# A change to a kernel

A Trainium2 kernel in raw Bass. Each change is traced through the code before it is run; then its result is given, and at the end why.

## The inputs

From the reference program:

~~~python
kernel_name = 'mk_macaron_d1_jaxref_r2_6da5e8'
~~~

The reference program's inputs, by name, type and shape:

~~~text
L0_attn_x: float32 [8, 1024, 512]
L0_attn_Wq: float32 [512, 512]
L0_attn_bq: float32 [512]
L0_attn_Wk: float32 [512, 512]
L0_attn_bk: float32 [512]
L0_attn_Wv: float32 [512, 512]
L0_attn_bv: float32 [512]
L0_attn_Wo: float32 [512, 512]
L0_attn_bo: float32 [512]
L0_ffn_w_router: float32 [512, 32]
L0_ffn_w_gate: float32 [32, 512, 512]
L0_ffn_w_up: float32 [32, 512, 512]
L0_ffn_w_down: float32 [32, 512, 512]
~~~

## The kernel

This version passes the check below. Parts that the changes do not touch are left out, as marked.

~~~python
import concourse.bass as bass
from concourse import mybir
from contextlib import ExitStack
F32 = mybir.dt.float32
F32R = mybir.dt.float32r
BF16 = mybir.dt.bfloat16
I32 = mybir.dt.int32
U32 = mybir.dt.uint32
ALU = mybir.AluOpType
ACT = mybir.ActivationFunctionType
AX = mybir.AxisListType
P = 128
B, L, D = 8, 1024, 512
T = B * L
# ... lines 15 to 23 stand in the diff
KF = F // P
TJ = 4
GROUP = TJ * P
NG = T // GROUP
EPS = 1e-5
BANK = 512
def past(count):
    return max(count, 0) if isinstance(count, int) else count
def work_out(eng, *counts):
    for count in counts:
        if not isinstance(count, int):
            eng.compute_val(count)
def rounds(eng, n, body):
    assert n % 2 == 0 and n >= 4
    body(0, 0)
    body(0, 1)
    if n > 4:
        with eng.Fori(1, n // 2 - 1) as i:
            body(i, 0)
            body(i, 1)
    body(n // 2 - 1, 0)
    body(n // 2 - 1, 1)
def after_first(i, par):
    return not isinstance(i, int) or 2 * i + par > 0
def rounds_ahead(eng, n, body):
    def pair(i, more=True):
        body(i, 0, (i, 1), (i + 1, 0) if more else None)
        body(i, 1, (i + 1, 0) if more else None, (i + 1, 1) if more else None)
# ... lines 52 to 55 left out
def rounds_deep(eng, n, body):
    def pair(i, left=2):
        rs = [(i + k // 2, k % 2) if k // 2 <= left else None for k in range(6)]
        body(i, 0, rs[0:5])
        body(i, 1, rs[1:6])
# ... lines 61 to 65 left out
def rounds_by(depth, eng, n, body):
    assert n % depth == 0 and n >= 2 * depth
    for b in range(depth):
        body(0, b, depth)
    with eng.Fori(1, n // depth - 1) as i:
        for b in range(depth):
            body(i, b, depth)
    for b in range(depth):
        body(n // depth - 1, b, depth - 1 - b)
def rounds_out(depth, n, body):
    assert n % depth == 0
    for p in range(n):
        body(p // depth, p % depth, min(n - 1 - p, depth))
class Chain:
    def __init__(self, sem, steps):
        self.sem, self.steps = sem, steps
# ... lines 82 to 89 left out
class Space:
    def __init__(self, nc, name):
        self.nc, self.name, self.ctx, self.sems = nc, name, ExitStack(), []
    def sb(self, name, shape, dt=F32):
        return self.ctx.enter_context(self.nc.sbuf_tensor(f"{self.name}_{name}", shape, dt))
    def ps(self, name, shape, dt=F32):
        return self.ctx.enter_context(self.nc.psum_tensor(f"{self.name}_{name}", shape, dt))
    def bank(self, name, n):
        return self.ps(name, [P, BANK])[:, 0:n]
    def sem(self, name):
        self.sems.append(self.ctx.enter_context(self.nc.semaphore(f"{self.name}_{name}")))
        return self.sems[-1]
    def pair(self, make, name, *a):
        return [make(f"{name}_{i}", *a) for i in range(2)]
    def clear(self):
        nums = sorted(s.num for s in self.sems)
        lo = nums[0]
        for a, b in zip(nums, nums[1:] + [None]):
            if b != a + 1:
                self.nc.all_engine_barrier(sems_to_clear=range(lo, a + 1))
                lo = b
# ... lines 111 to 113 left out
def matmul3(nc, out, lhs, rhs, start, stop):
    nc.tensor.matmul(out, lhs[0], rhs[0], start=start, stop=False)
    nc.tensor.matmul(out, lhs[0], rhs[1], start=False, stop=False)
    return nc.tensor.matmul(out, lhs[1], rhs[0], start=False, stop=stop)
def tiles(ap):
    return ap.rearrange("(j p) n -> p j n", p=P)
def route(nc, name, moved, x_in, wr, cst, base_out, table, attn=None):
    S = Space(nc, name)
    sb, ps, sem = S.sb, S.ps, S.sem
    with S.ctx:
        ident = sb("ident", [P, P])
# ... lines 125 to 127 left out
        iota = sb("iota", [P, E])
        tokf = sb("tokf", [P, TJ])
        wr_sb = sb("wr", [P, KD, E])
        unset = sb("unset", [P, NOSLOT // P, META], I32)
        eps = sb("eps", [P, 1])
        run = sb("run", [P, E], BF16)
        x = S.pair(sb, "x", [P, TJ, D])
        xn = S.pair(sb, "xn", [P, TJ, D])
        base = S.pair(sb, "base", [P, TJ, D])
# ... lines 137 to 147 left out
        shifted = sb("shifted", [P, TJ, E])
        ex = sb("ex", [P, TJ, E])
# ... lines 150 to 161 left out
        tp = S.pair(ps, "tp", [P, KD, P])
        logits = S.bank("logits", TJ * E).rearrange("p (j e) -> p j e", e=E)
        posp = S.bank("posp", TJ * E).rearrange("p (j e) -> p j e", e=E)
        s_const = sem("s_const")
# ... lines 166 to 179 left out
        s_tp = sem("s_tp")
# ... lines 181 to 216 left out
        met = (s_const, 16 * n_const)
# ... lines 218 to 223 left out
        def _(sp):
            if attn:
                sp.dma_start(sums[:, :], sums_in).then_inc(s_sums, 16)
            sp.dma_start(ident[:, :], cst["ident"]).then_inc(s_const, 16)
            sp.dma_start(trif[:, :], cst["tri"]).then_inc(s_const, 16)
            sp.dma_start(iota[:, :], cst["iota"]).then_inc(s_const, 16)
            sp.dma_start(tokf[:, :], cst["tok"]).then_inc(s_const, 16)
            sp.dma_start(wr_sb[:, :, :], wr.rearrange("(k p) e -> p k e", p=P)).then_inc(s_const, 16)
            if attn:
                sp.dma_start(bo_sb[:, :], bo.rearrange("(o n) -> o n", o=1).broadcast_to([P, D])).then_inc(s_const, 16)
                sp.dma_start(wraw[:, :, :], woT.rearrange("(k p) n -> p k n", p=P)).then_inc(s_const, 16)
# ... lines 235 to 237 left out
            def load(i, par):
                sp.wait_ge(s_xn, past(TJ * (2 * i + par - 1)))
                sp.wait_ge(s_base, past(TJ * (2 * i + par - 1)))
                sp.dma_start(x[par][:, :, :], x_ap(x_in, i, par)).then_inc(s_x[par], 16)
            def load_ao(i, par):
                sp.wait_ge(s_ao_lo, past(2 * i + par - 1))
# ... lines 244 to 253 left out
            def step(i, par, ahead):
# ... lines 255 to 284 left out
        def _(pool):
# ... lines 286 to 299 left out
            def scatter(r, par):
# ... lines 301 to 303 left out
                for j in range(TJ):
                    nc.gpsimd.indirect_dma_start(
                        out=table[0:NOSLOT, :], out_offset=bass.IndirectOffsetOnAxis(ap=slot_i[par][:, j:j + 1], axis=0),
                        in_=pay[par][:, j, :], in_offset=None,
                        bounds_check=NOSLOT - 1, oob_is_err=False).then_inc(s_scat[par], 16)
            def step(i, par, ahead):
# ... lines 310 to 325 left out
        def _(act):
# ... lines 327 to 353 left out
            def step(i, par, ahead):
# ... lines 355 to 378 left out
        def _(dve):
# ... lines 380 to 382 left out
            dve.wait_ge(s_const, 16 * n_const)
            dve.wait_ge(s_memset, 5)
            nc.vector.tensor_copy(tri[:, :], trif[:, :]).then_inc(s_setup, 1)
            if attn:
                nc.vector.tensor_copy(wo[0][:, :, :], wraw[:, :, :]).then_inc(s_wo, 1)
                dve.wait_ge(s_wo, 1)
                nc.vector.tensor_tensor(out=wo[1][:, :, :], in0=wraw[:, :, :], in1=wo[0][:, :, :].bitcast(F32),
                                        op=ALU.subtract).then_inc(s_wo, 1)
            def bias(i, par):
                dve.wait_ge(s_x[par], 16 * (i + 1))
                nc.vector.tensor_tensor(out=x[par][:, :, :], in0=x[par][:, :, :],
                                        in1=bo_sb[:, :].unsqueeze(1).broadcast_to([P, TJ, D]),
                                        op=ALU.add).then_inc(s_xb, 1)
            def measure(i, par, js):
# ... lines 397 to 400 left out
                for j in js:
                    n = TJ * r + j
                    if attn:
                        dve.wait_ge(s_op, n + 1)
                        nc.vector.tensor_tensor(out=x[par][:, j, :], in0=x[par][:, j, :], in1=op[j][:, :],
                                                op=ALU.add).then_inc(s_x2, 1)
                        dve.wait_ge(s_x2, n + 1)
                    dve.wait_ge(s_mv, past(n - 1))
                    nc.vector.bn_stats(stats[j % 2][:, :], x[par][:, j, :]).then_inc(s_stats, 1)
                    work_out(dve, n + 1, r, TJ * r)
                    dve.wait_ge(*met)
# ... lines 412 to 415 left out
            def normalise(i, par):
                r = 2 * i + par
                dve.wait_ge(s_std, r + 1)
                dve.wait_ge(s_mv, TJ * (r + 1))
                nc.vector.reciprocal(rstd[:, :], std[:, :]).then_inc(s_rstd, 1)
                nc.vector.tensor_scalar(stdh[:, :], std[:, :], 0.5, None, ALU.add).then_inc(s_stdh, 1)
                dve.wait_ge(s_rstd, r + 1)
                dve.wait_ge(s_tp, past(TJ * r - TJ))
                for j in range(TJ):
                    nc.vector.tensor_scalar(xn[par][:, j, :], x[par][:, j, :], mv[:, j, 0:1], rstd[:, j:j + 1],
                                            ALU.subtract, ALU.mult).then_inc(s_xn, 1)
                dve.wait_ge(s_stdh, r + 1)
                dve.wait_ge(s_base, past(TJ * (r - 1)))
                nc.vector.tensor_scalar(grow[par][:, :], rstd[:, :], 0.5, 1.0, ALU.mult, ALU.add).then_inc(s_lin, 1)
                nc.vector.scalar_tensor_tensor(shift[par][:, :], mv[:, :, 0], -0.5, rstd[:, :],
                                               ALU.mult, ALU.mult).then_inc(s_lin, 1)
                nc.vector.tensor_copy(hold[par][:, :, 0], mv[:, :, 0]).then_inc(s_hold, 1)
                nc.vector.reciprocal(hold[par][:, :, 1], stdh[:, :]).then_inc(s_hold, 1)
            def choose(i, par):
                r = 2 * i + par
                work_out(dve, TJ * (r + 1))
                dve.wait_ge(*met)
# ... lines 438 to 441 left out
                dve.wait_ge(*met)
# ... lines 443 to 445 left out
                nc.vector.tensor_tensor(out=shifted[:, :, :], in0=logits[:, :, :],
                                        in1=top[:, :, 0:1].broadcast_to([P, TJ, E]),
                                        op=ALU.subtract).then_inc(s_shifted, 1)
# ... lines 449 to 453 left out
                nc.vector.tensor_tensor(out=onehot[:, :, :], in0=iota[:, :].unsqueeze(1).broadcast_to([P, TJ, E]),
                                        in1=idxf[:, :].unsqueeze(2).broadcast_to([P, TJ, E]),
                                        op=ALU.is_equal).then_inc(s_onehot, 1)
            def gates(i, par):
                r = 2 * i + par
                dve.wait_ge(s_exp, r + 1)
                pick.link(nc.vector.tensor_reduce(out=den[:, :], in_=ex[:, :, :], axis=AX.X, op=ALU.add))
                pick.link(nc.vector.reciprocal(gate[:, :], den[:, :]))
                dve.wait_ge(s_onehot, r + 1)
                pick.link(nc.vector.tensor_reduce(out=seen[:, :], in_=onehot[:, :, :].rearrange("p j e -> p e j"),
                                                  axis=AX.X, op=ALU.add))
            def slots(i, par):
                r = 2 * i + par
                dve.wait_ge(s_pos, r + 1)
                nc.vector.tensor_tensor(out=run[:, :], in0=run[:, :], in1=seen[:, :], op=ALU.add).then_inc(s_run, 1)
                place.start(dve, r)
                place.link(nc.vector.tensor_tensor(out=picked[:, :, :], in0=posp[:, :, :], in1=onehot[:, :, :],
                                                   op=ALU.mult))
                place.link(nc.vector.tensor_reduce(out=pos[:, :], in_=picked[:, :, :], axis=AX.X, op=ALU.add))
                place.link(nc.vector.tensor_scalar(ok[:, :], pos[:, :], float(C), None, ALU.is_le))
                place.link(nc.vector.scalar_tensor_tensor(slot[:, :], idxf[:, :], float(CP), pos[:, :],
                                                          ALU.mult, ALU.add))
                place.link(nc.vector.scalar_tensor_tensor(slot2[:, :], slot[:, :], -1.0 - NOSLOT, ok[:, :],
                                                          ALU.add, ALU.mult))
                dve.wait_ge(s_scat[par], 16 * TJ * i)
                dve.wait_ge(s_hold, 2 * (r + 1))
                place.link(nc.vector.tensor_scalar(slot_i[par][:, :], slot2[:, :], float(NOSLOT), None, ALU.add))
                place.link(nc.vector.tensor_copy(pay[par][:, :, 0], tokf[:, :]))
                place.link(nc.vector.tensor_scalar(tokf[:, :], tokf[:, :], float(GROUP), None, ALU.add))
                place.link(nc.vector.tensor_copy(pay[par][:, :, 2:4].bitcast(F32), hold[par][:, :, :]))
                nc.vector.scalar_tensor_tensor(pay[par][:, :, 1].bitcast(F32), gate[:, :], 0.5, ok[:, :],
                                               ALU.mult, ALU.mult).then_inc(s_slots, 1)
                work_out(dve, r + 1, r + 1)
                dve.wait_ge(*met)
                dve.wait_ge(s_slots, r + 1)
                dve.wait_ge(s_run, r + 1)
            def step(i, par, ahead):
                if attn and ahead[1]:
                    normalise(*ahead[1])
# ... lines 493 to 501 left out
                else:
# ... lines 503 to 508 left out
                    if ahead[2]:
                        normalise(*ahead[2])
            for par in range(2):
# ... lines 512 to 514 left out
                if not attn or par == 0:
                    normalise(0, par)
            rounds_deep(dve, NG, step)
        @block.tensor
        def _(pe):
            pe.wait_ge(s_const, 16 * n_const)
# ... lines 521 to 524 left out
            def project(i, par, j):
# ... lines 526 to 528 left out
                pe.wait_ge(s_x2, past(n - TJ + 1))
                for k in range(KD):
                    last = matmul3(nc, op[j][:, :], [a[:, k, j * P:(j + 1) * P] for a in ao[par]],
                                   [w[:, k, :] for w in wo], k == 0, k == KD - 1)
                last.then_inc(s_op, 1)
            def turn(i, par, j):
                n = TJ * (2 * i + par) + j
                pe.wait_ge(s_xn, n + 1)
                pe.wait_ge(s_xnT, past(n - 1))
                for k in range(KD):
                    last = nc.tensor.transpose(tp[j % 2][:, k, :], xn[par][:, j, k * P:(k + 1) * P], ident[:, :])
                last.then_inc(s_tp, 1)
            def products(i, par, j):
# ... lines 542 to 545 left out
                for k in range(KD):
                    last = nc.tensor.matmul(logits[:, j, :], xnT[j % 2][:, k, :], wr_sb[:, k, :],
                                            start=k == 0, stop=k == KD - 1)
                last.then_inc(s_logits, 1)
            def positions(i, par):
# ... lines 551 to 554 left out
                for j in range(TJ):
                    nc.tensor.matmul(posp[:, j, :], tri[:, :], onehot[:, j, :], start=True, stop=False)
                    for before in range(j):
                        nc.tensor.matmul(posp[:, j, :], ones[:, :], onehot[:, before, :], start=False, stop=False)
                    last = nc.tensor.matmul(posp[:, j, :], ones[:, :], run[:, :], start=False, stop=True)
                last.then_inc(s_pos, 1)
            def step(i, par, ahead):
                for j in range(TJ + 1):
                    if attn and ahead[2] and j < TJ:
                        project(*ahead[2], j)
                    if ahead[1] and j < TJ:
                        turn(*ahead[1], j)
                    if j == (1 if attn else 0):
                        positions(i, par)
                    if ahead[1] and j > 0:
                        products(*ahead[1], j - 1)
            if attn:
                for par in range(2):
                    for j in range(TJ):
                        project(0, par, j)
            for j in range(TJ + 1):
                if j < TJ:
                    turn(0, 0, j)
                if j > 0:
                    products(0, 0, j - 1)
            rounds_deep(pe, NG, step)
def experts(nc, name, moved, rows, table, wg, wu, wd, cst):
# ... lines 582 to 608 stand in the diff
        s_xh = sem("s_xh")
        s_xl = sem("s_xl")
        s_gu = sem("s_gu")
        s_sg = sem("s_sg")
        s_af = sem("s_af")
        s_ah = sem("s_ah")
        s_al = sem("s_al")
# ... lines 616 to 623 stand in the diff
            return DEPTH * i + b
        def turns(i, b):
# ... lines 626 to 687 stand in the diff
            e, par = number(i, b), b % 2
            act.wait_ge(s_raw[w][par], 16 * (turns(i, b) + 1))
            act.wait_ge(s_gu, past(KF * (e - 1)))
            act.wait_ge(s_y, past(CT * (e - 1)))
            nc.scalar.activation(split[w][par][0][:, :, :], raw[w][par][:, :, :], ACT.Copy).then_inc(s_hi, 1)
        def lo_weight(dve, w, i, b):
            e, par = number(i, b), b % 2
            dve.wait_ge(s_hi, 3 * e + w + 1)
            nc.vector.tensor_tensor(out=split[w][par][1][:, :, :], in0=raw[w][par][:, :, :],
# ... lines 697 to 707 stand in the diff
                for f in range(KF):
                    n = KF * e + f
                    act.wait_ge(s_gu, n + 1)
                    act.wait_ge(s_af, past(n - 1))
                    nc.scalar.activation(sg[f % 2][:, :], gp[f % 2][:, :], ACT.Silu).then_inc(s_sg, 1)
# ... lines 713 to 746 stand in the diff
                for f in range(KF):
# ... lines 748 to 805 stand in the diff
                n = CT * e + c
                if c == 0:
                    pe.wait_ge(s_lo, 3 * e + 3)
                pe.wait_ge(s_yc, past(n - 1))
                for f in range(KF):
# ... lines 811 to 834 stand in the diff
    NB = 4
    NQ = 2 * KD
    NU = NQ // 2
    HALF = HD // 2
    with S.ctx:
        ident = sb("ident", [P, P])
        eps = sb("eps", [P, 1])
        cos = sb("cos", [P, L])
        sin = sb("sin", [P, L])
        w = [S.pair(sb, f"w{m}", [P, KD, D], F32R) for m in range(3)]
        wraw = [sb(f"wraw{m}", [P, KD, D]) for m in range(3)]
        bqk = [sb(f"b{m}", [P, KD]) for m in range(2)]
        bv = sb("bv", [P, D])
        x = S.pair(sb, "x", [P, TJ, D])
        xa = sb("xa", [P, TJ, D])
        stats = S.pair(sb, "stats", [P, 6])
        mv = sb("mv", [P, TJ, 2])
        std = sb("std", [P, TJ])
        rstd = sb("rstd", [P, TJ])
        xT = [S.pair(sb, f"xT{par}", [P, KD, GROUP], F32R) for par in range(2)]
        ac = S.pair(sb, "ac", [P, GROUP])
        as_ = S.pair(sb, "as", [P, GROUP])
        bc = S.pair(sb, "bc", [P, GROUP])
        bs = S.pair(sb, "bs", [P, GROUP])
        qh = [sb(f"qh{t}", [P, GROUP], F32R) for t in range(NB)]
        ql = [sb(f"ql{t}", [P, GROUP], F32R) for t in range(NB)]
        v = [sb(f"v{j}", [P, NH, HD]) for j in range(TJ)]
        tp = S.pair(ps, "tp", [P, KD, P])
        pp = [ps(f"pp{t}", [P, GROUP]) for t in range(NB)]
        vp = S.pair(ps, "vp", [P, D])
        s_ident = sem("s_ident")
        s_const = sem("s_const")
# ... lines 867 to 876 left out
        s_tp = sem("s_tp")
        s_xh = sem("s_xh")
        s_xl = sem("s_xl")
# ... lines 880 to 889 left out
        met = (s_ident, 16)
        N_CONST = 5
        ORDER = (0, 2, 1)
        def rows(ap, i, par):
            return tiles(ap[bass.ds((2 * i + par) * GROUP, GROUP), :])
        @block.sync
        def _(sp):
            def load(i, par):
                sp.wait_ge(s_xa, past(TJ * (2 * i + par - 1)))
                sp.dma_start(x[par][:, :, :], rows(x_in, i, par)).then_inc(s_x[par], 16)
            def store_q(i, par, t):
                sp.wait_ge(s_ql, NQ * (2 * i + par) + t + 1)
                out = (q_out, k_out)[t // KD]
                g, side = t % KD // 2, t % 2
                for part, s in ((0, qh), (1, ql)):
                    rows_of = out[part, bass.ds(i, 1), g * 2 * P:(g + 1) * 2 * P, par * GROUP:(par + 1) * GROUP].rearrange(
                        "o (h e d) q -> e (o h) d q", e=2, d=HALF)
                    sp.dma_start(rows_of[side], s[t % NB][:, :].bitcast(F32)).then_inc(s_q_stored[t % NB], 16)
            def store_v(i, par, j):
                sp.wait_ge(s_v, TJ * (2 * i + par) + j + 1)
                sp.dma_start(v_out[bass.ds(i, 1), :, par * GROUP + j * P:par * GROUP + (j + 1) * P, :].rearrange(
# ... lines 911 to 913 left out
            sp.dma_start(ident[:, :], cst["ident"]).then_inc(s_ident, 16)
            for m in ORDER:
                sp.dma_start(wraw[m][:, :, :], wT[m].rearrange("(k p) n -> p k n", p=P)).then_inc(s_wraw[m], 16)
            for m in range(2):
                sp.dma_start(bqk[m][:, :], bias[m]).then_inc(s_const, 16)
            for dst, src in ((cos, cst["cos"]), (sin, cst["sin"])):
                sp.dma_start(dst[:, :], src).then_inc(s_const, 16)
            sp.dma_start(bv[:, :], bias[2].rearrange("(o n) -> o n", o=1).broadcast_to([P, D])).then_inc(s_const, 16)
            load(0, 1)
            def step(i, par, nxt, far):
# ... lines 924 to 932 left out
            rounds_ahead(sp, NG, step)
            sp.wait_ge(s_const, 16 * N_CONST)
# ... lines 935 to 939 left out
        def _(pool):
            nc.gpsimd.memset(eps[:, :], EPS).then_inc(s_memset, 1)
            def turn(i, par, u):
                n = NU * (2 * i + par) + u
                pool.wait_ge(s_mul, 4 * n + 3)
                nc.gpsimd.tensor_tensor(out=ac[u % 2][:, :], in0=ac[u % 2][:, :], in1=bs[u % 2][:, :],
                                        op=ALU.subtract).then_inc(s_rot, 1)
                pool.wait_ge(s_mul, 4 * n + 4)
                nc.gpsimd.tensor_tensor(out=bc[u % 2][:, :], in0=bc[u % 2][:, :], in1=as_[u % 2][:, :],
                                        op=ALU.add).then_inc(s_rot, 1)
            def lo_q(i, par, t):
# ... lines 951 to 954 left out
                nc.gpsimd.tensor_tensor(out=ql[t % NB][:, :], in0=q[:, :], in1=qh[t % NB][:, :].bitcast(F32),
                                        op=ALU.subtract).then_inc(s_ql, 1)
            def step(i, par, nxt, far):
                for u in range(NU):
                    turn(i, par, u)
# ... lines 960 to 963 left out
        def _(act):
# ... lines 965 to 969 left out
            def hi_w(m):
                act.wait_ge(s_wraw[m], 16)
                nc.scalar.activation(w[m][0][:, :, :], wraw[m][:, :, :], ACT.Copy).then_inc(s_wh, 1)
            def hi_x(i, par, j):
                n = TJ * (2 * i + par) + j
                act.wait_ge(s_tp, n + 1)
                act.wait_ge(s_vp, past(TJ * (2 * i + par - 1)))
                nc.scalar.activation(xT[par][0][:, :, j * P:(j + 1) * P], tp[j % 2][:, :, :],
                                     ACT.Copy).then_inc(s_xh, 1)
            def hi_q(i, par, t):
# ... lines 980 to 983 left out
                nc.scalar.activation(qh[t % NB][:, :], q[:, :], ACT.Copy).then_inc(s_qh, 1)
            def step(i, par, nxt, far):
# ... lines 986 to 1001 left out
        def _(dve):
            dve.wait_ge(s_ident, 16)
            dve.wait_ge(s_memset, 1)
            def lo_w(m):
                dve.wait_ge(s_wh, ORDER.index(m) + 1)
                nc.vector.tensor_tensor(out=w[m][1][:, :, :], in0=wraw[m][:, :, :], in1=w[m][0][:, :, :].bitcast(F32),
                                        op=ALU.subtract).then_inc(s_w, 1)
            def measure(i, par, js):
                r = 2 * i + par
                dve.wait_ge(s_x[par], 16 * (i + 1))
                for j in js:
                    dve.wait_ge(s_mv, past(TJ * r + j - 1))
                    nc.vector.bn_stats(stats[j % 2][:, :], x[par][:, j, :]).then_inc(s_stats, 1)
                for j in js:
                    work_out(dve, TJ * r + j + 1, r, TJ * r)
                    dve.wait_ge(*met)
# ... lines 1018 to 1021 left out
            def normalise(i, par):
                r = 2 * i + par
                dve.wait_ge(s_std, r + 1)
                dve.wait_ge(s_mv, TJ * (r + 1))
                nc.vector.reciprocal(rstd[:, :], std[:, :]).then_inc(s_rstd, 1)
                dve.wait_ge(s_rstd, r + 1)
                dve.wait_ge(s_tp, TJ * r)
                for j in range(TJ):
                    nc.vector.tensor_scalar(xa[:, j, :], x[par][:, j, :], mv[:, j, 0:1], rstd[:, j:j + 1],
                                            ALU.subtract, ALU.mult).then_inc(s_xa, 1)
            def lo_x(i, par, j):
                n = TJ * (2 * i + par) + j
                dve.wait_ge(s_xh, n + 1)
                nc.vector.tensor_tensor(out=xT[par][1][:, :, j * P:(j + 1) * P], in0=tp[j % 2][:, :, :],
                                        in1=xT[par][0][:, :, j * P:(j + 1) * P].bitcast(F32),
                                        op=ALU.subtract).then_inc(s_xl, 1)
            def multiply(i, par, t):
# ... lines 1039 to 1042 left out
                if t % 2 == 0:
                    dve.wait_ge(s_ql, past(n - 2))
                for out, table in ((ac, cos), (as_, sin)) if t % 2 == 0 else ((bs, sin), (bc, cos)):
                    nc.vector.scalar_tensor_tensor(out[u % 2][:, :], pp[t % NB][:, :],
                                                   bqk[t // KD][:, t % KD:t % KD + 1], table[:, pos],
                                                   ALU.add, ALU.mult).then_inc(s_mul, 1)
            def copy_v(i, par, j):
# ... lines 1050 to 1052 left out
                nc.vector.tensor_tensor(out=v[j][:, :, :],
                                        in0=vp[j % 2][:, :].rearrange("p (h d) -> p h d", h=NH),
                                        in1=bv[:, :].rearrange("p (h d) -> p h d", h=NH), op=ALU.add).then_inc(s_v, 1)
            def step(i, par, nxt, far):
# ... lines 1057 to 1082 left out
        def _(pe):
            pe.wait_ge(s_ident, 16)
            def turn(i, par, j):
                n = TJ * (2 * i + par) + j
                pe.wait_ge(s_xa, n + 1)
                pe.wait_ge(s_xl, past(n - 1))
                for k in range(KD):
                    last = nc.tensor.transpose(tp[j % 2][:, k, :], xa[:, j, k * P:(k + 1) * P], ident[:, :])
                last.then_inc(s_tp, 1)
            def project(i, par, t):
# ... lines 1093 to 1097 left out
                for k in range(KD):
                    last = matmul3(nc, pp[t % NB][:, :], [s[:, k, c * P:(c + 1) * P] for s in w[m]],
                                   [s[:, k, :] for s in xT[par]], k == 0, k == KD - 1)
                last.then_inc(s_pp, 1)
            def values(i, par, j):
# ... lines 1103 to 1106 left out
                for k in range(KD):
                    last = matmul3(nc, vp[j % 2][:, :], [s[:, k, j * P:(j + 1) * P] for s in xT[par]],
                                   [s[:, k, :] for s in w[2]], k == 0, k == KD - 1)
                last.then_inc(s_vp, 1)
            def step(i, par, nxt, far):
# ... lines 1112 to 1122 left out
def attention(nc, name, q_in, k_in, v_in, cst, ao_out, sum_out):
    S = Space(nc, name)
    sb, ps, sem = S.sb, S.ps, S.sem
    NP = B * NH // 2
    KT = L // P
    HALF = L // 2
# ... lines 1129 to 1131 left out
    DEPTH = 4
    RING = 4
# ... lines 1134 to 1137 left out
    with S.ctx:
        ident = sb("ident", [P, P])
# ... lines 1140 to 1154 left out
        s_const = sem("s_const")
# ... lines 1156 to 1177 left out
        def ahead(i, b, k):
            return i + (b + k) // DEPTH, (b + k) % DEPTH
        @block.sync
        def _(sp):
            sp.dma_start(ident[:, :], cst["ident"]).then_inc(s_const, 16)
            def load(i, b):
# ... lines 1184 to 1192 left out
                for c in range(2):
                    rows = slice(2 * c * HD, 2 * (c + 1) * HD)
# ... lines 1195 to 1210 left out
            def step(i, b, left):
# ... lines 1212 to 1223 left out
        def _(pool):
# ... lines 1225 to 1230 left out
            def add(p, g, h):
# ... lines 1232 to 1235 left out
            def step(i, b, left):
# ... lines 1237 to 1241 left out
        def _(act):
# ... lines 1243 to 1262 left out
            def step(i, b, left):
                p = DEPTH * i + b
                last = None
                if i + b > 0:
                    k = DEPTH // 2 * i + b // 2 if b % 2 else DEPTH // 2 * i + b // 2 - 1
                    last = p - 1, (b + 1) % 2, k
# ... lines 1269 to 1283 left out
        def _(dve):
            dve.wait_ge(s_const, 16)
            dve.wait_ge(s_memset, 3 + DEPTH)
            def maxima(i, b, qt):
# ... lines 1288 to 1291 left out
                nc.vector.tensor_reduce(out=big[b % 2][:, :, qt, 0], in_=mx[:, :, :, :].rearrange("p h c k -> p h (c k)"),
                                        axis=AX.X, op=ALU.max).then_inc(s_max, 1)
# ... lines 1294 to 1297 left out
            def step(i, b, left):
# ... lines 1299 to 1313 left out
        def _(pe):
            pe.wait_ge(s_const, 16)
            pe.wait_ge(s_memset, 3 + DEPTH)
            def rough(i, b, qt):
# ... lines 1318 to 1321 left out
                for c in range(2):
                    for h in range(2):
                        rows = slice((2 * c + h) * HD, (2 * c + h + 1) * HD)
                        last = nc.tensor.matmul(mx[:, h, c, :], mq[b][rows, qt * P:(qt + 1) * P], mk[b][rows, :],
                                                start=True, stop=True)
                last.then_inc(s_mx, 1)
            def row(i, b):
# ... lines 1329 to 1331 left out
                for t in range(KT // 2):
                    for h in range(2):
                        for c in range(2):
                            last = nc.tensor.matmul(zp[tile(h, c), t * P:(t + 1) * P], big[b % 2][:, h, c * (KT // 2) + t, :],
# ... lines 1336 to 1344 left out
            def products(p, b, kt):
# ... lines 1346 to 1348 left out
                for h in range(2):
                    for c in range(2):
                        last = nc.tensor.matmul(op[tile(h, c), :], v[b][:, kt, h, :], pr[h][kt % RING][:, half(c)],
                                                start=kt == 0, stop=kt == KT - 1)
                last.then_inc(s_v, 1)
            def totals(p, g, left):
# ... lines 1355 to 1359 left out
                for h in range(2):
                    for c in range(2):
                        last = nc.tensor.matmul(zp[tile(h, c), :], ones[:, :], pairsum[h][g % 2][:, half(c)],
                                                start=g == 0, stop=g == NG2 - 1)
                last.then_inc(s_z, 1)
            def step(i, b, left):
                p = DEPTH * i + b
                nxt = ahead(i, b, 1)
# ... lines 1368 to 1403 left out
def macaron(nc, x, wq, bq, wk, bk, wv, bv, wo, bo, w_router, w_gate, w_up, w_down,
            c_ident, c_tri, c_iota, c_tok, c_cos, c_sin, out):
    cst = {"ident": c_ident, "tri": c_tri, "iota": c_iota, "tok": c_tok, "cos": c_cos, "sin": c_sin}
    def dram(name, shape, dt=F32):
        return nc.dram_tensor(name, shape, dt, kind="Internal").ap()
    table = [dram(f"table{n}", [NOSLOT, META], I32) for n in range(2)]
# ... lines 1410 to 1443 left out
    def w(name, turned=False):
# ... lines 1445 to 1469 left out
~~~

## The check

Each version is built for the chip and then run in the instruction-level simulator with its race detector on. The run must end, and the outputs must be finite and agree with the reference within bounds. A version can fail by a data race, a semaphore race, a deadlock, NaN or inf, wrong values, a read of memory that it has not written, or a refusal by the build. The simulator fills memory that was never written with NaN and refuses most reads of bytes that still belong to an earlier tile.

## Change 1, to the kernel above

~~~diff
--- before.py
+++ after.py
@@ -15,9 +15,7 @@
 NH, HD = 16, 32
 E, F = 32, 512
 C = (5 * T + 4 * E - 1) // (4 * E)
-CT = (C + P - 1) // P
-CW = 4 * (-(-C // (4 * CT)))
-CP = CT * CW
+CP = C
 NOSLOT = E * CP
 META = 4
 KD = D // P
@@ -582,27 +580,37 @@
     S = Space(nc, name)
     sb, ps, sem = S.sb, S.ps, S.sem
     DEPTH = 4
+    FULL = C // P
+    REST = C - FULL * P
+    HALF = D // 2
+    XW = FULL * D + HALF
+    CT = FULL + 1
+    KH = KD // 2
     with S.ctx:
         ident = sb("ident", [P, P])
+        side = sb("side", [P, 1])
         raw = [S.pair(sb, f"raw{w}", [P, KD, F]) for w in range(3)]
         split = [[S.pair(sb, f"w{w}_{par}", [P, KD, F], F32R) for par in range(2)] for w in range(3)]
-        meta = [sb(f"meta{b}", [CW, CT, META], I32) for b in range(DEPTH)]
-        xg = [sb(f"xg{b}", [CW, CT, D]) for b in range(DEPTH)]
-        xn = sb("xn", [CW, CT, D])
-        xT = S.pair(sb, "xT", [P, KD, CP], F32R)
-        sg = S.pair(sb, "sg", [P, CP])
-        af = S.pair(sb, "af", [P, CP])
-        aT = S.pair(sb, "aT", [P, KF, CP], F32R)
-        tp = S.pair(S.bank, "tp", CP)
-        gp = S.pair(S.bank, "gp", CP)
-        up = S.pair(S.bank, "up", CP)
-        yp = S.pair(ps, "yp", [CW, D])
+        meta = [sb(f"meta{b}", [P, CT, META], I32) for b in range(DEPTH)]
+        half_i = [sb(f"half_i{b}", [P, 1], I32) for b in range(DEPTH)]
+        xg = [sb(f"xg{b}", [P, XW]) for b in range(DEPTH)]
+        xn = sb("xn", [P, XW])
+        xT = S.pair(sb, "xT", [P, 2, KH, C], F32R)
+        sg = S.pair(sb, "sg", [P, C])
+        af = sb("af", [P, KF, C])
+        aT = S.pair(sb, "aT", [P, KF, FULL * P], F32R)
+        tp = ps("tp", [P, 2, BANK])
+        gp = S.pair(S.bank, "gp", C)
+        up = S.pair(S.bank, "up", C)
+        yp = S.pair(ps, "yp", [P, D])
         s_const = sem("s_const")
+        s_side = sem("s_side")
         s_blank = sem("s_blank")
         s_raw = [S.pair(sem, f"s_raw{w}") for w in range(3)]
         s_hi = sem("s_hi")
         s_lo = sem("s_lo")
         s_meta = [sem(f"s_meta{b}") for b in range(DEPTH)]
+        s_half = sem("s_half")
         s_xg, s_out = moved[0:DEPTH], moved[DEPTH:2 * DEPTH]
         s_xn = sem("s_xn")
         s_tp = sem("s_tp")
@@ -616,8 +624,9 @@
         s_y = sem("s_y")
         s_yc = sem("s_yc")
         block = S.block()
-        met = (s_const, 16)
         weights = [wg, wu, wd]
+        half_rows = rows.rearrange("t (h n) -> (t h) n", h=2)
+        N_META = 3
         def ahead(i, b, k):
             return i + (b + k) // DEPTH, (b + k) % DEPTH
         def number(i, b):
@@ -626,62 +635,88 @@
             return DEPTH // 2 * i + b // 2
         def w_ap(w, e):
             return weights[w][bass.ds(e, 1), :, :].rearrange("o (k p) f -> p (o k) f", p=P)
+        def piece(t, c):
+            return t[:, c * D:(c + 1) * D] if c < FULL else t[:, FULL * D:XW]
+        def chunks(t, m, lo, hi):
+            return t[:, :, m, lo:hi]
+        def turned(m, rest):
+            if rest:
+                return tp[:, 0, FULL * P:(FULL + 1) * P].rearrange("p (h t) -> p h t", h=2)
+            return tp[:, :, 0:FULL * P]
         @block.sync
         def _(sp):
-            sp.dma_start(ident[:, :], cst["ident"]).then_inc(s_const, 16)
-            def load_raw(i, b):
+            def load_raw(i, b, ws):
                 e, par = number(i, b), b % 2
-                for w in range(3):
+                for w in ws:
                     sp.wait_ge(s_hi, past(3 * (e - 2) + w + 1))
                     sp.wait_ge(s_lo, past(3 * (e - 2) + w + 1))
+                    if w == 2:
+                        sp.wait_ge(s_y, past(CT * (e - 1)))
                     sp.dma_start(raw[w][par][:, :, :], w_ap(w, e)).then_inc(s_raw[w][par], 16)
             def load_meta(i, b):
                 sp.wait_ge(s_out[b], 16 * CT * i)
-                sp.dma_start(meta[b][:, :, :], table[bass.ds(number(i, b) * CP, CP), :].rearrange(
-                    "(p c) o -> p c o", p=CW)).then_inc(s_meta[b], 16)
+                e = number(i, b)
+                sp.dma_start(meta[b][:, 0:FULL, :], table[bass.ds(e * CP, FULL * P), :].rearrange(
+                    "(p c) o -> p c o", p=P)).then_inc(s_meta[b], 16)
+                for h in range(2):
+                    sp.dma_start(meta[b][h * REST:(h + 1) * REST, FULL, :],
+                                 table[bass.ds(e * CP + FULL * P, REST), :]).then_inc(s_meta[b], 16)
             def step(i, b, left):
                 if left >= 2:
-                    load_raw(*ahead(i, b, 2))
+                    load_raw(*ahead(i, b, 2), range(3))
                 if left >= 3:
                     load_meta(*ahead(i, b, 3))
-            for b in range(3):
+            load_meta(0, 0)
+            load_raw(0, 0, (0,))
+            sp.dma_start(ident[:, :], cst["ident"]).then_inc(s_const, 16)
+            load_raw(0, 0, (1,))
+            for b in (1, 2):
                 load_meta(0, b)
-            load_raw(0, 0)
-            load_raw(0, 1)
-            rounds_by(DEPTH, sp, E, step)
+            sp.wait_ge(s_xg[0], 16 * CT)
+            load_raw(0, 0, (2,))
+            load_raw(0, 1, range(3))
+            rounds_out(DEPTH, E, step)
         @block.gpsimd
         def _(pool):
-            for b in range(DEPTH):
-                nc.gpsimd.memset(xg[b][:, :, :], 0.0).then_inc(s_blank, 1)
-            pool.wait_ge(*met)
-            pool.wait_ge(s_blank, DEPTH)
+            for h in range(2):
+                nc.gpsimd.memset(side[h * REST:(h + 1) * REST, :], float(h)).then_inc(s_side, 1)
+            pool.wait_ge(s_side, 2)
             def gather(i, b):
-                work_out(pool, 16 * (i + 1), 16 * CT * i)
-                pool.wait_ge(*met)
-                pool.wait_ge(s_meta[b], 16 * (i + 1))
+                e = number(i, b)
+                pool.wait_ge(s_meta[b], 16 * N_META * (i + 1))
                 pool.wait_ge(s_out[b], 16 * CT * i)
-                for c in range(CT):
+                pool.wait_ge(s_blank, b + 1)
+                nc.gpsimd.tensor_scalar(half_i[b][:, :], meta[b][:, FULL, 0:1], 2.0, side[:, 0:1],
+                                        ALU.mult, ALU.add).then_inc(s_half, 1)
+                for c in range(FULL):
                     nc.gpsimd.indirect_dma_start(
-                        out=xg[b][:, c, :], out_offset=None, in_=rows,
+                        out=piece(xg[b], c), out_offset=None, in_=rows,
                         in_offset=bass.IndirectOffsetOnAxis(ap=meta[b][:, c, 0:1], axis=0),
                         bounds_check=T - 1, oob_is_err=False).then_inc(s_xg[b], 16)
+                pool.wait_ge(s_half, e + 1)
+                nc.gpsimd.indirect_dma_start(
+                    out=piece(xg[b], FULL), out_offset=None, in_=half_rows,
+                    in_offset=bass.IndirectOffsetOnAxis(ap=half_i[b][:, 0:1], axis=0),
+                    bounds_check=2 * T - 1, oob_is_err=False).then_inc(s_xg[b], 16)
             def scatter(i, b):
                 e = number(i, b)
-                work_out(pool, CT * (e + 1))
-                pool.wait_ge(*met)
                 pool.wait_ge(s_yc, CT * (e + 1))
-                for c in range(CT):
+                for c in range(FULL):
                     nc.gpsimd.indirect_dma_start(
                         out=rows, out_offset=bass.IndirectOffsetOnAxis(ap=meta[b][:, c, 0:1], axis=0),
-                        in_=xg[b][:, c, :], in_offset=None,
+                        in_=piece(xg[b], c), in_offset=None,
                         bounds_check=T - 1, oob_is_err=False).then_inc(s_out[b], 16)
+                nc.gpsimd.indirect_dma_start(
+                    out=half_rows, out_offset=bass.IndirectOffsetOnAxis(ap=half_i[b][:, 0:1], axis=0),
+                    in_=piece(xg[b], FULL), in_offset=None,
+                    bounds_check=2 * T - 1, oob_is_err=False).then_inc(s_out[b], 16)
             def step(i, b, left):
                 if left >= 2:
                     gather(*ahead(i, b, 2))
                 scatter(i, b)
             gather(0, 0)
             gather(0, 1)
-            rounds_by(DEPTH, pool, E, step)
+            rounds_out(DEPTH, E, step)
             for b in range(DEPTH):
                 pool.wait_ge(s_out[b], 16 * CT * (E // DEPTH))
         def hi_weight(act, w, i, b):
@@ -697,11 +732,12 @@
                                     in1=split[w][par][0][:, :, :].bitcast(F32), op=ALU.subtract).then_inc(s_lo, 1)
         @block.scalar
         def _(act):
-            def hi_x(i, b, k):
+            def hi_x(i, b, m):
                 e = number(i, b)
-                act.wait_ge(s_tp, KD * e + k + 1)
+                act.wait_ge(s_tp, KH * e + m + 1)
                 act.wait_ge(s_gu, KF * e)
-                nc.scalar.activation(xT[0][:, k, :], tp[k % 2][:, :], ACT.Copy).then_inc(s_xh, 1)
+                nc.scalar.activation(chunks(xT[0], m, 0, FULL * P), turned(m, False), ACT.Copy).then_inc(s_xh, 1)
+                nc.scalar.activation(chunks(xT[0], m, FULL * P, C), turned(m, True), ACT.Copy).then_inc(s_xh, 1)
             def step(i, b, left):
                 e = number(i, b)
                 nxt = ahead(i, b, 1)
@@ -713,34 +749,41 @@
                     if left and f < 2:
                         hi_weight(act, f, *nxt)
                 if left:
-                    for k in range(KD):
-                        hi_x(*nxt, k)
+                    for m in range(KH):
+                        hi_x(*nxt, m)
                     hi_weight(act, 2, *nxt)
-            for w in range(3):
-                hi_weight(act, w, 0, 0)
-            for k in range(KD):
-                hi_x(0, 0, k)
-            rounds_by(DEPTH, act, E, step)
+            hi_weight(act, 0, 0, 0)
+            hi_weight(act, 1, 0, 0)
+            for m in range(KH):
+                hi_x(0, 0, m)
+            hi_weight(act, 2, 0, 0)
+            rounds_out(DEPTH, E, step)
         @block.vector
         def _(dve):
+            for b in range(DEPTH):
+                nc.vector.memset(xg[b][:, :], 0.0).then_inc(s_blank, 1)
             def normalise(i, b):
                 e = number(i, b)
                 dve.wait_ge(s_xg[b], 16 * CT * (i + 1))
-                dve.wait_ge(s_tp, KD * e)
+                dve.wait_ge(s_tp, KH * e)
                 for c in range(CT):
-                    nc.vector.tensor_scalar(xn[:, c, :], xg[b][:, c, :], meta[b][:, c, 2:3].bitcast(F32),
+                    nc.vector.tensor_scalar(piece(xn, c), piece(xg[b], c), meta[b][:, c, 2:3].bitcast(F32),
                                             meta[b][:, c, 3:4].bitcast(F32),
                                             ALU.subtract, ALU.mult).then_inc(s_xn, 1)
-            def lo_x(i, b, k):
+            def lo_x(i, b, m):
                 e = number(i, b)
-                dve.wait_ge(s_xh, KD * e + k + 1)
-                nc.vector.tensor_tensor(out=xT[1][:, k, :], in0=tp[k % 2][:, :],
-                                        in1=xT[0][:, k, :].bitcast(F32), op=ALU.subtract).then_inc(s_xl, 1)
+                dve.wait_ge(s_xh, KD * e + 2 * m + 2)
+                for rest in range(2):
+                    lo, hi = (FULL * P, C) if rest else (0, FULL * P)
+                    nc.vector.tensor_tensor(out=chunks(xT[1], m, lo, hi), in0=turned(m, rest),
+                                            in1=chunks(xT[0], m, lo, hi).bitcast(F32),
+                                            op=ALU.subtract).then_inc(s_xl, 1)
             def add_y(i, b, c):
                 e = number(i, b)
                 dve.wait_ge(s_y, CT * e + c + 1)
-                nc.vector.scalar_tensor_tensor(xg[b][:, c, :], yp[c % 2][:, :], meta[b][:, c, 1:2].bitcast(F32),
-                                               xg[b][:, c, :], ALU.mult, ALU.add).then_inc(s_yc, 1)
+                nc.vector.scalar_tensor_tensor(piece(xg[b], c), yp[c % 2][:, 0:D if c < FULL else HALF],
+                                               meta[b][:, c, 1:2].bitcast(F32),
+                                               piece(xg[b], c), ALU.mult, ALU.add).then_inc(s_yc, 1)
             def step(i, b, left):
                 e = number(i, b)
                 nxt = ahead(i, b, 1)
@@ -748,58 +791,67 @@
                     n = KF * e + f
                     dve.wait_ge(s_sg, n + 1)
                     dve.wait_ge(s_al, past(n - 1))
-                    nc.vector.tensor_tensor(out=af[f % 2][:, :], in0=up[f % 2][:, :], in1=sg[f % 2][:, :],
+                    dve.wait_ge(s_y, CT * e)
+                    nc.vector.tensor_tensor(out=af[:, f, :], in0=up[f % 2][:, :], in1=sg[f % 2][:, :],
                                             op=ALU.mult).then_inc(s_af, 1)
                     dve.wait_ge(s_af, n + 1)
-                    dve.wait_ge(s_y, CT * e)
-                    nc.vector.tensor_copy(aT[0][:, f, :], af[f % 2][:, :]).then_inc(s_ah, 1)
+                    nc.vector.tensor_copy(aT[0][:, f, :], af[:, f, 0:FULL * P]).then_inc(s_ah, 1)
                     dve.wait_ge(s_ah, n + 1)
-                    nc.vector.tensor_tensor(out=aT[1][:, f, :], in0=af[f % 2][:, :],
+                    nc.vector.tensor_tensor(out=aT[1][:, f, :], in0=af[:, f, 0:FULL * P],
                                             in1=aT[0][:, f, :].bitcast(F32), op=ALU.subtract).then_inc(s_al, 1)
-                    if left and f < 2:
-                        lo_weight(dve, f, *nxt)
+                    if left and f == 0:
+                        lo_weight(dve, 0, *nxt)
+                    if left and f == 1:
+                        normalise(*nxt)
                     if left and f == 2:
-                        normalise(*nxt)
+                        lo_weight(dve, 1, *nxt)
                 if left:
                     lo_x(*nxt, 0)
+                add_y(i, b, 0)
+                if left:
                     lo_x(*nxt, 1)
-                for c in range(CT):
+                for c in range(1, CT):
                     add_y(i, b, c)
-                    if left and c + 2 < KD:
-                        lo_x(*nxt, c + 2)
                 if left:
                     lo_weight(dve, 2, *nxt)
+            lo_weight(dve, 0, 0, 0)
             normalise(0, 0)
-            for w in range(3):
-                lo_weight(dve, w, 0, 0)
-            for k in range(KD):
-                lo_x(0, 0, k)
-            rounds_by(DEPTH, dve, E, step)
+            lo_weight(dve, 1, 0, 0)
+            for m in range(KH):
+                lo_x(0, 0, m)
+            lo_weight(dve, 2, 0, 0)
+            rounds_out(DEPTH, E, step)
         @block.tensor
         def _(pe):
             pe.wait_ge(s_const, 16)
-            def turn(i, b, k):
+            def turn(i, b, m):
                 e = number(i, b)
                 pe.wait_ge(s_xn, CT * (e + 1))
-                pe.wait_ge(s_xl, past(KD * e + k - 1))
-                for c in range(CT):
-                    last = nc.tensor.transpose(tp[k % 2][:, c * CW:(c + 1) * CW],
-                                               xn[:, c, k * P:(k + 1) * P],
-                                               ident[0:CW, 0:CW])
-                last.then_inc(s_tp, 1)
+                pe.wait_ge(s_xl, KD * e + 2 * m)
+                for h in range(2):
+                    k = KH * h + m
+                    for c in range(FULL):
+                        nc.tensor.transpose(tp[:, h, c * P:(c + 1) * P],
+                                            xn[:, c * D + k * P:c * D + (k + 1) * P], ident[:, :])
+                nc.tensor.transpose(tp[:, 0, FULL * P:(FULL + 1) * P],
+                                    xn[:, FULL * D + m * P:FULL * D + (m + 1) * P], ident[:, :]).then_inc(s_tp, 1)
             def gate_up(i, b):
                 e, par = number(i, b), b % 2
-                pe.wait_ge(s_lo, 3 * e + 2)
                 for f in range(KF):
                     n = KF * e + f
                     pe.wait_ge(s_af, past(n - 1))
                     for w, out in ((0, gp), (1, up)):
-                        for k in range(KD):
+                        if f == 0:
+                            pe.wait_ge(s_lo, 3 * e + w + 1)
+                        for m in range(KH):
                             if f == 0 and w == 0:
-                                pe.wait_ge(s_xl, KD * e + k + 1)
-                            last = matmul3(nc, out[f % 2][:, :],
-                                           [s[:, k, f * P:(f + 1) * P] for s in split[w][par]],
-                                           [s[:, k, :] for s in xT], k == 0, k == KD - 1)
+                                pe.wait_ge(s_xl, KD * e + 2 * m + 2)
+                            for h in range(2):
+                                k = KH * h + m
+                                last = matmul3(nc, out[f % 2][:, :],
+                                               [s[:, k, f * P:(f + 1) * P] for s in split[w][par]],
+                                               [s[:, h, m, :] for s in xT],
+                                               (m, h) == (0, 0), (m, h) == (KH - 1, 1))
                     last.then_inc(s_gu, 1)
             def down(i, b, c):
                 e, par = number(i, b), b % 2
@@ -811,24 +863,34 @@
                     if c == 0:
                         pe.wait_ge(s_al, KF * e + f + 1)
                     last = matmul3(nc, yp[c % 2][:, :],
-                                   [a[:, f, c * CW:(c + 1) * CW] for a in aT],
+                                   [a[:, f, c * P:(c + 1) * P] for a in aT],
                                    [s[:, f, :] for s in split[2][par]], f == 0, f == KF - 1)
+                last.then_inc(s_y, 1)
+            def down_rest(i, b):
+                e, par = number(i, b), b % 2
+                pe.wait_ge(s_af, KF * (e + 1))
+                pe.wait_ge(s_yc, CT * e + FULL - 1)
+                for f in range(KF):
+                    for h in range(2):
+                        last = nc.tensor.matmul(yp[FULL % 2][h * REST:(h + 1) * REST, 0:HALF],
+                                                af[:, f, FULL * P:C], raw[2][par][:, f, h * HALF:(h + 1) * HALF],
+                                                start=f == 0, stop=f == KF - 1)
                 last.then_inc(s_y, 1)
             def step(i, b, left):
                 nxt = ahead(i, b, 1)
                 if left:
                     turn(*nxt, 0)
+                down(i, b, 0)
+                if left:
                     turn(*nxt, 1)
-                for c in range(CT):
-                    down(i, b, c)
-                    if left and c + 2 < KD:
-                        turn(*nxt, c + 2)
+                down(i, b, 1)
+                down_rest(i, b)
                 if left:
                     gate_up(*nxt)
-            for k in range(KD):
-                turn(0, 0, k)
+            for m in range(KH):
+                turn(0, 0, m)
             gate_up(0, 0)
-            rounds_by(DEPTH, pe, E, step)
+            rounds_out(DEPTH, E, step)
 def qkv(nc, name, x_in, wT, bias, cst, q_out, k_out, v_out):
     S = Space(nc, name)
     sb, ps, sem = S.sb, S.ps, S.sem
~~~

### Trace

**Step 1. The hunks.**
- Constants: `CP = C`; module `CT` and `CW` removed; `NOSLOT = E * CP`.
- `experts` head: local `FULL, REST, HALF, XW, CT, KH`; new `side`, `half_i`, `s_side`, `s_half`; `meta`, `xg`, `xn`, `xT`, `af`, `aT`, `tp`, `yp` reshaped.
- `met` removed; `half_rows`, `N_META`, `piece`, `chunks`, `turned` added.
- SP: `load_raw` takes `ws` and waits on `s_y`; three meta DMAs; new prologue; `rounds_out`.
- Pool: `side` memsets, `half_i`, a half-row gather and scatter; `xg` memsets leave.
- ACT: `hi_x` makes two copies; prologue reordered.
- DVE: `xg` memsets; `lo_x` doubled; `af` indexed by f; order changed.
- PE: `turn` per m, `gate_up` waits, new `down_rest`.

**Step 2. Constants.** C = (40960+127)//128 = 320. Before: CT 3, CW 108, CP 324. After: FULL 2, REST 64, HALF 256, XW 1280, CT 3, KH 2, KD = KF = 4. NOSLOT = 10240 = 80·128, so `unset` still tiles. `pos <= C` gives slot `idx*320+pos-1` inside the expert's 320 rows. The writes of `unset` and the semaphores `moved` are left out.

**Step 3. Space.** PSUM: `tp` 2 banks, `gp` 2, `up` 2, `yp` 2, total 8. SBUF per partition: `raw` 48 KiB, `split` 96, `xg` 20, `xn` 5, `xT` 10, `sg` 2.5, `af` 5, `aT` 8, `ident` 0.5, small tiles below 0.5: about 195.5 KiB against about 208.

**Step 4. Meta and gathers.** `load_meta` gives 3×16 = 48 per use, matching `16 * N_META * (i + 1)`. Column FULL is written on partitions 0–63 and 64–127, both from rows 256–319. `half_i = 2*tok + side`, so partition p takes half 0 and p+64 half 1 of one token; indices are unique. Token ids below 8192 are exact in fp32. An unset id above T−1 doubles to above 2T−1 and is skipped; its value is left out. GpSimd on SBUF is legal, and input, scalar and output all start at partition 0. `side` is covered by `s_side >= 2`. The gather reads `half_i` after `s_half >= e + 1`; gathers run in e order 0, 1, 2, …, so the count is exact. Is `half_i[b]` rewritten under a scatter? `pool.wait_ge(s_out[b], 16 * CT * i)` precedes the write, with three scatters per use. `s_blank >= b + 1` names the DVE memset of `xg[b]`.

**Step 5. Removed Pool waits.** `met` served `work_out` in the dynamic loop; with `rounds_out` every count is an integer, and Pool never reads `ident`.

**Step 6. Transposes.** `turn(e, m)` writes banks h = 0, 1 at columns 0–255, plus bank 0 at 256–383, where output column p is partition p, viewed as (h, t). Row d of column (h, t) is feature h·256 + m·128 + d, which is chunk k = 2h + m, as in `gate_up`. `xT` token order is the two full tiles, then 64 rest tokens. `tp` is now single: `turn(e,0)` waits `s_xl >= 4e`, both ops of `lo_x(e-1,1)`; `turn(e,1)` waits 4e+2. `lo_x` waits `s_xh >= 4e+2m+2`, both ACT copies, so PE, ACT and DVE take the banks in turn. For e=0: 0, 2; e=31: 124, 126.

**Step 7. Overwrites of `xT`, `xn`, `af`, `aT`.** `hi_x` waits `s_gu >= 4e` (all of `gate_up(e-1)`), and `lo_x` inherits it through `s_xh`. `normalise(e)` waits `s_tp >= 2e`, both turns of e−1, although it moved to f=1. `af[:, f]` is written after `s_y >= 3e`, the increment on the last matmul of `down_rest(e-1)`; the Trainium skill, "TensorE: Matmul & The Clock Gate", states that matmuls end in program order. The same wait precedes the `aT` writes. `down_rest` reads `af` after `s_af >= 4(e+1)`.

**Step 8. New read of `raw[2][par]` by PE.** Written by DMA? `down(e,0)` waits `s_lo >= 3e+3`, which follows `hi_weight(2,e)` and its `s_raw` wait; this sequencer wait precedes `down_rest`. Overwritten early? `load_raw(e+2, w=2)` waits `s_y >= 3(e+1)`, i.e. `down_rest(e)` done. For e=0 the load of expert 2 waits for 3. Both operands are plain F32, a pairing `products` also uses.

**Step 9. `yp` and its accumulation.** `down_rest` writes `yp[0]` after `s_yc >= 3e+1` (`add_y(e,0)`). `down(e,0)` waits `s_yc >= 3e-1` only, which is `add_y(e-1,1)`, while `add_y(e-1,2)` now reads `yp[0]`. With CT=3 the old code had the same sequence of `c % 2`. Does something else close it? `down(e,0)` waits `s_al >= 4e+1` before its first matmul; that DVE op of step e comes after `add_y(e-1,2)`, whose completion it does not await by queue position alone. DVE step e f=0 waits `s_sg`, `s_al`, `s_y`, `s_af`, `s_ah`, none being `s_yc`. `turn(e+1,0)` waits `s_xn` from `normalise(e+1)`, which waits `s_xg` of expert e+1; that gather is issued in Pool step e−1 before `scatter(e-1)`, so it carries only `s_yc >= 3(e-1)`. No semaphore names `add_y(e-1,2)` directly. The order rests on a later DVE instruction's increment, the DVE queue being strict FIFO per the Trainium skill, "PSUM — Partial Sum Buffer"; a read by an earlier instruction precedes the completion of one several instructions later, with semaphore waits between. The lines are unchanged and the checker accepted this edge before.

The two groups interleave in one bank: h=0 on quadrants 0–1, h=1 on 2–3. That page says a start clears bits only over the quadrants written, so they are independent. They are column tiles, K=128, one row tile.

**Step 10. Semaphore order and deadlock.** `s_hi` and `s_lo` keep order 0, 1, 2 per expert. Prologue: `meta0` → gather 0 → `s_xg[0]=48` → SP loads `raw[2]`; `normalise(0)` follows `lo_weight(0)`, needing only `raw0`. `hi_x` needs `ident`, issued before the SP wait. Steady: DVE f=0 `lo_weight(0,e+1)` needs `hi_weight(0,e+1)`, waiting `s_gu >= 4e`, `s_y >= 3e`, met earlier. `normalise(e+1)` needs a gather issued after `scatter(e-2)`. PE order `turn0, down0, turn1, down1, rest` meets DVE order `lo_x0, add_y0, lo_x1, add_y1, add_y2` and ACT `hi_x0, hi_x1` without a cycle. SP step e stalls on `s_y >= 3(e+1)`, then loads `meta(e+3)`, needed by Pool step e+1. `raw[2]` of expert e+1 was loaded in step e−1 after `down_rest(e-1)`, which does not depend on it. Last trip: left=0 skips all look-ahead; `s_out` ends at 48·8.

**Step 11. Same-engine neighbours.** The doubled copies write disjoint columns. `add_y` writes `xg` that `normalise` read; `s_y` follows `s_xn` through PE. `load_meta` waits `s_out`, downstream of all three `add_y`.

**Step 12. Forecast.** No certain fault was found. The riskiest new access is PE reading `raw[2][par]` in `down_rest`, closed by `sp.wait_ge(s_y, past(CT * (e - 1)))`. Residual risks are a builder refusal of the GpSimd int32 `tensor_scalar` or the partition-64 matmul output, and the `yp[0]` edge. The version is expected to pass.

Verdict before the run: it passes the check (chance of passing: 77 in 100).

### Result

The version passed the check. It also gave the right result on a Trainium2 chip.

## Why change 1 passed

A near version failed with a data race:

~~~text
PsumBankConflict: PSUM bank conflict (core 0): DVE READ(e1_tp) and the earlier Activation READ(e1_tp) both use PSUM bank 0, partitions 0-31, and nothing orders them: the earlier instruction is Activation instruction #164 and engine DVE is only synchronized with Activation instructions through #163.
Prior Instruction I-3358 : ACT Activation out=[dt.float32r@e1_xT_0_set+256:[[1280, 128], [640, 2], [1, 64]]] in=[dt.float32@e1_tp_set+256:[[1024, 128], [1, 128]], 0, 1, 0] func=ActivationFunctionType.Copy  update:S[e1_s_xh]++1
[cut]
~~~

From that version to this one:

~~~diff
--- before.py
+++ after.py
@@ -773,7 +773,7 @@
             def lo_x(i, b, m):
                 e = number(i, b)
+                dve.wait_ge(s_xh, KD * e + 2 * m + 2)
                 for rest in range(2):
                     lo, hi = (FULL * P, C) if rest else (0, FULL * P)
-                    dve.wait_ge(s_xh, KD * e + 2 * m + rest + 1)
                     nc.vector.tensor_tensor(out=chunks(xT[1], m, lo, hi), in0=turned(m, rest),
                                             in1=chunks(xT[0], m, lo, hi).bitcast(F32),
~~~

The tightest place is `tp`, now one two-bank tile that ScalarE and VectorE both read. `hi_x` makes two copies: `turned(m, False)`, columns 0–255 of both banks, then `turned(m, True)`, columns 256–383 of the first bank. Each raises `s_xh` by 1.

The deciding rule is in the Trainium skill, "PSUM — Partial Sum Buffer": two engines on one bank and quadrant collide, read against read included, even on disjoint columns. The message applies the same rule.

`dve.wait_ge(s_xh, KD * e + 2 * m + 2)` holds both subtractions of `lo_x` until both copies are complete: 2 for e=0, m=0, and 128 for e=31, m=1.

The near version waited for `KD * e + 2 * m + rest + 1`, so its first subtraction needed only the first copy. It could read the first bank while the second copy did. The message names that copy: I-3358 reads 128 columns of `e1_tp` from offset 256 and writes `e1_xT_0` at offset 256, which is m=0. DVE is synchronized through #163, one short of #164. The DVE instruction is not printed; it is likely the `rest` = 0 subtraction. The near version on a chip: not run.

Before the change each k had one copy out of its `tp[k % 2]` bank, so a wait for that copy was enough.

The trace in hindsight. Step 6 decided it: `lo_x` waits for "both ACT copies". Step 12 ranked `raw[2][par]` as riskiest, while the near failure lay in `tp`.

Step 9 is false in "The lines are unchanged": `add_y` was rewritten; the `s_yc` wait in `down` is what stayed. Its `yp[0]` edge rests on VectorE queue order.

The recounted numbers hold: C 320, NOSLOT 10240, 8 banks, 195 KiB before the small tiles.

The result settles the builder doubts: the GpSimd int32 `tensor_scalar` and the partition-64 matmul output were accepted, and the checker accepted the `yp[0]` edge.

Steps 2 and 4 rested on the left-out `unset` writes; step 8's comparison with `products` rested on the unprinted dtype of `xnT`.

To carry over. When a change packs two regions into one PSUM bank and quadrant and splits one engine's read into several instructions, check that the other engine's first read of that bank and quadrant waits for the last of them. Disjoint columns and read-only access do not make the overlap safe.
